# Rescheduling the second and third pipeline turns, the attention tail and the start of the final output stage across ACT, PE and DVE

A Trainium2 kernel in raw Bass, reviewed for correctness before it was run.

## The reference

~~~python
import numpy as np
import jax
import jax.numpy as jnp
def _softmax(x, axis=-1):
    return jax.nn.softmax(x, axis=axis)
def _gelu(x):
    return jax.nn.gelu(x, approximate=True)
def _silu(x):
    return jax.nn.silu(x)
def _sigmoid(x):
    return jax.nn.sigmoid(x)
def _layernorm(x, axis=-1, eps=1e-05):
    m = jnp.mean(x, axis=axis, keepdims=True)
    v = jnp.var(x, axis=axis, keepdims=True)
    return (x - m) / jnp.sqrt(v + eps)
def _scatter_add(tgt, idx, src, axis=0):
    return tgt.at[idx].add(src)
def _segment_sum(src, seg, n):
    return jax.ops.segment_sum(src, seg, n)
kernel_name = 'mk_gnn_ffn_d1_gnn_r8_f3a2f8'
def setup_inputs(seed: int=0):
    np.random.seed(seed)
    _w = jnp.asarray
    def _rec_inputs():
        import jax
        import jax.numpy as jnp
        _gk = jax.random.key(seed)
        x = -0.0003713 + 1 * jax.random.normal(jax.random.fold_in(_gk, 1), (6250, 256), jnp.float32)
        _s = jax.random.randint(jax.random.fold_in(_gk, 2), (50000,), 0, 6250, jnp.int32)
        _d = jax.random.randint(jax.random.fold_in(_gk, 3), (50000,), 0, 6250, jnp.int32)
        _loop = jnp.arange(6250, dtype=jnp.int32)
        src = jnp.concatenate([_s, _d, _loop])
        dst = jnp.concatenate([_d, _s, _loop])
        _o = jnp.argsort(dst, stable=True)
        src = src[_o]
        dst = dst[_o]
        return (x, src, dst)
    x, src, dst = _rec_inputs()
    def _L0_gnn_setup():
        import jax, jax.numpy as jnp
        import numpy as np
        N = 6250
        E = 100000
        D_IN = 256
        D_H = 512
        D_OUT = 256
        key = jax.random.key(seed)
        ks = jax.random.split(key, 12)
        s = lambda d: 1.0 / np.sqrt(d)
        x = jax.random.normal(ks[0], (N, D_IN), dtype=jnp.float32)
        edge_index = jax.random.randint(ks[1], (2, E), 0, N, dtype=jnp.int64)
        W_rel = jax.random.uniform(ks[2], (D_IN, D_H), jnp.float32, -s(D_IN), s(D_IN))
        b_rel = jax.random.uniform(ks[3], (D_H,), jnp.float32, -s(D_IN), s(D_IN))
        W_root = jax.random.uniform(ks[4], (D_IN, D_H), jnp.float32, -s(D_IN), s(D_IN))
        W_ih = jax.random.uniform(ks[5], (4 * D_H, D_H), jnp.float32, -s(D_H), s(D_H))
        W_hh = jax.random.uniform(ks[6], (4 * D_H, D_H), jnp.float32, -s(D_H), s(D_H))
        b_ih = jax.random.uniform(ks[7], (4 * D_H,), jnp.float32, -s(D_H), s(D_H))
        b_hh = jax.random.uniform(ks[8], (4 * D_H,), jnp.float32, -s(D_H), s(D_H))
        W_fc = jax.random.uniform(ks[9], (D_H, D_OUT), jnp.float32, -s(D_H), s(D_H))
        b_fc = jax.random.uniform(ks[10], (D_OUT,), jnp.float32, -s(D_H), s(D_H))
        return {'x': x, 'edge_index': edge_index, 'W_rel': W_rel, 'b_rel': b_rel, 'W_root': W_root, 'W_ih': W_ih, 'W_hh': W_hh, 'b_ih': b_ih, 'b_hh': b_hh, 'W_fc': W_fc, 'b_fc': b_fc}
    _L0_gnn_all = _L0_gnn_setup()
    _L0_gnn_in = {k: v for k, v in _L0_gnn_all.items() if k in ('W_rel', 'b_rel', 'W_root', 'W_ih', 'W_hh', 'b_ih', 'b_hh', 'W_fc', 'b_fc')}
    del _L0_gnn_all
    def _L0_ffn_setup():
        import jax, jax.numpy as jnp
        import numpy as np
        DIM = 256
        H = 8
        D = 64
        G = 64
        INNER = H * D
        SCALE = D ** (-0.5)
        key = jax.random.key(seed)
        ks = jax.random.split(key, 12)
        B, N = (4, 2048)
        x = jax.random.normal(ks[0], (B, N, DIM), dtype=jnp.float32)
        s = lambda fan_in: 1.0 / np.sqrt(fan_in)
        W_fx = jax.random.normal(ks[1], (DIM, INNER), dtype=jnp.float32) * s(DIM)
        b_fx = jnp.zeros((INNER,), dtype=jnp.float32)
        W_x = jax.random.normal(ks[2], (DIM, INNER), dtype=jnp.float32) * s(DIM)
        b_x = jnp.zeros((INNER,), dtype=jnp.float32)
        A = jax.random.normal(ks[3], (G, D), dtype=jnp.float32)
        Q, _ = jnp.linalg.qr(A.T)
        W_slice = Q[:, :G].astype(jnp.float32)
        b_slice = jnp.zeros((G,), dtype=jnp.float32)
        W_q = jax.random.normal(ks[4], (D, D), dtype=jnp.float32) * s(D)
        W_k = jax.random.normal(ks[5], (D, D), dtype=jnp.float32) * s(D)
        W_v = jax.random.normal(ks[6], (D, D), dtype=jnp.float32) * s(D)
        W_out = jax.random.normal(ks[7], (INNER, DIM), dtype=jnp.float32) * s(INNER)
        b_out = jnp.zeros((DIM,), dtype=jnp.float32)
        temperature = jnp.ones((1, H, 1, 1), dtype=jnp.float32) * 0.5
        return {'x': x, 'W_fx': W_fx, 'b_fx': b_fx, 'W_x': W_x, 'b_x': b_x, 'W_slice': W_slice, 'b_slice': b_slice, 'W_q': W_q, 'W_k': W_k, 'W_v': W_v, 'W_out': W_out, 'b_out': b_out, 'temperature': temperature}
    _L0_ffn_all = _L0_ffn_setup()
    _L0_ffn_in = {k: v for k, v in _L0_ffn_all.items() if k in ('W_fx', 'b_fx', 'W_x', 'b_x', 'W_slice', 'b_slice', 'W_q', 'W_k', 'W_v', 'W_out', 'b_out', 'temperature')}
    del _L0_ffn_all
    return {'x': x, 'src': src, 'dst': dst, 'L0_gnn_W_rel': _L0_gnn_in['W_rel'], 'L0_gnn_b_rel': _L0_gnn_in['b_rel'], 'L0_gnn_W_root': _L0_gnn_in['W_root'], 'L0_gnn_W_ih': _L0_gnn_in['W_ih'], 'L0_gnn_W_hh': _L0_gnn_in['W_hh'], 'L0_gnn_b_ih': _L0_gnn_in['b_ih'], 'L0_gnn_b_hh': _L0_gnn_in['b_hh'], 'L0_gnn_W_fc': _L0_gnn_in['W_fc'], 'L0_gnn_b_fc': _L0_gnn_in['b_fc'], 'L0_ffn_W_fx': _L0_ffn_in['W_fx'], 'L0_ffn_b_fx': _L0_ffn_in['b_fx'], 'L0_ffn_W_x': _L0_ffn_in['W_x'], 'L0_ffn_b_x': _L0_ffn_in['b_x'], 'L0_ffn_W_slice': _L0_ffn_in['W_slice'], 'L0_ffn_b_slice': _L0_ffn_in['b_slice'], 'L0_ffn_W_q': _L0_ffn_in['W_q'], 'L0_ffn_W_k': _L0_ffn_in['W_k'], 'L0_ffn_W_v': _L0_ffn_in['W_v'], 'L0_ffn_W_out': _L0_ffn_in['W_out'], 'L0_ffn_b_out': _L0_ffn_in['b_out'], 'L0_ffn_temperature': _L0_ffn_in['temperature']}
def reference(x, src, dst, L0_gnn_W_rel, L0_gnn_b_rel, L0_gnn_W_root, L0_gnn_W_ih, L0_gnn_W_hh, L0_gnn_b_ih, L0_gnn_b_hh, L0_gnn_W_fc, L0_gnn_b_fc, L0_ffn_W_fx, L0_ffn_b_fx, L0_ffn_W_x, L0_ffn_b_x, L0_ffn_W_slice, L0_ffn_b_slice, L0_ffn_W_q, L0_ffn_W_k, L0_ffn_W_v, L0_ffn_W_out, L0_ffn_b_out, L0_ffn_temperature):
    import jax
    import jax.numpy as jnp
    def _L0_gnn_ref(x, edge_index, W_rel, b_rel, W_root, W_ih, W_hh, b_ih, b_hh, W_fc, b_fc):
        import jax, jax.numpy as jnp
        import numpy as np
        N = 6250
        E = 100000
        D_IN = 256
        D_H = 512
        D_OUT = 256
        src, dst = (edge_index[0], edge_index[1])
        agg = jax.ops.segment_sum(x[src], dst, num_segments=N)
        h = jax.nn.relu(agg @ W_rel + b_rel + x @ W_root)
        gates = h @ W_ih.T + b_ih + b_hh
        i, f, g, o = jnp.split(gates, 4, axis=-1)
        c = jax.nn.sigmoid(i) * jnp.tanh(g)
        h_lstm = jax.nn.sigmoid(o) * jnp.tanh(c)
        return h_lstm @ W_fc + b_fc
    def _L0_ffn_ref(x, W_fx, b_fx, W_x, b_x, W_slice, b_slice, W_q, W_k, W_v, W_out, b_out, temperature):
        import jax, jax.numpy as jnp
        import numpy as np
        DIM = 256
        H = 8
        D = 64
        G = 64
        INNER = H * D
        SCALE = D ** (-0.5)
        B, N, _ = x.shape
        fx_mid = (x @ W_fx + b_fx).reshape(B, N, H, D).transpose(0, 2, 1, 3)
        x_mid = (x @ W_x + b_x).reshape(B, N, H, D).transpose(0, 2, 1, 3)
        temp = jnp.clip(temperature, 0.1, 5.0)
        slice_weights = jax.nn.softmax((x_mid @ W_slice + b_slice) / temp, axis=-1)
        slice_norm = slice_weights.sum(axis=2)
        slice_token = jnp.einsum('bhnc,bhng->bhgc', fx_mid, slice_weights)
        slice_token = slice_token / (slice_norm[..., None] + 1e-05)
        q = slice_token @ W_q
        k = slice_token @ W_k
        v = slice_token @ W_v
        attn = jax.nn.softmax(jnp.einsum('bhgc,bhkc->bhgk', q, k) * SCALE, axis=-1)
        out_slice = jnp.einsum('bhgk,bhkc->bhgc', attn, v)
        out_x = jnp.einsum('bhgc,bhng->bhnc', out_slice, slice_weights)
        out_x = out_x.transpose(0, 2, 1, 3).reshape(B, N, INNER)
        return out_x @ W_out + b_out
    edge_index = jnp.stack([src, dst])
    x = x + _L0_gnn_ref(_layernorm(x, axis=-1), edge_index, L0_gnn_W_rel, L0_gnn_b_rel, L0_gnn_W_root, L0_gnn_W_ih, L0_gnn_W_hh, L0_gnn_b_ih, L0_gnn_b_hh, L0_gnn_W_fc, L0_gnn_b_fc)
    x = x + _L0_ffn_ref(_layernorm(x, axis=-1)[None], L0_ffn_W_fx, L0_ffn_b_fx, L0_ffn_W_x, L0_ffn_b_x, L0_ffn_W_slice, L0_ffn_b_slice, L0_ffn_W_q, L0_ffn_W_k, L0_ffn_W_v, L0_ffn_W_out, L0_ffn_b_out, L0_ffn_temperature)[0]
    return x
_drawn_inputs = setup_inputs
def setup_inputs(seed=0):
    import zlib
    import numpy as np
    out = dict(_drawn_inputs(seed))
    spreads = {'L0_ffn_b_fx': (0.0, 0.1),
     'L0_ffn_b_x': (0.0, 0.8),
     'L0_ffn_b_slice': (0.0, 2.0),
     'L0_ffn_b_out': (0.0, 0.1),
     'L0_ffn_temperature': (0.5, 0.6)}
    factors = {'L0_gnn_b_rel': 8.0,
     'L0_gnn_b_ih': 8.0,
     'L0_gnn_b_hh': 8.0,
     'L0_ffn_W_x': 8.0,
     'L0_ffn_W_slice': 8.0,
     'L0_ffn_W_q': 8.0,
     'L0_ffn_W_k': 8.0}
    for name, (base, spread) in spreads.items():
        noise = np.random.default_rng([zlib.crc32(name.encode()), seed]).standard_normal(out[name].shape)
        drawn = base * np.exp(spread * noise) if base else spread * noise
        out[name] = jnp.asarray(drawn.astype(out[name].dtype))
    for name, factor in factors.items():
        out[name] = (out[name] * factor).astype(out[name].dtype)
    return out
~~~

## The kernel before

This version passed the check below.

Parts that the change does not touch are left out, as marked.

~~~python
from contextlib import ExitStack
import concourse.bass as bass
from concourse import mybir
F32 = mybir.dt.float32
F32R = mybir.dt.float32r
F16 = mybir.dt.float16
I32 = mybir.dt.int32
ALU = mybir.AluOpType
ACT = mybir.ActivationFunctionType
AX = mybir.AxisListType
ds = bass.ds
P = 128
EPS = 1e-5
def build_program(nc, a, out):
    N, C = a["x"].shape
    (E,) = a["src"].shape
    HID = a["W_rel"].shape[1]
    G = a["W_slice"].shape[1]
    D = a["W_slice"].shape[0]
    H = a["temperature"].shape[1]
    HG = H * G
    WN = 125
    NW = N // WN
    NP = NW // 2
    CH = 18
    HALF = CH // 2
    CAP = CH * P
    ROUNDS = -(-E // CAP)
    GW = 5
    NG = NW // GW
    EP = max(E + CAP, ROUNDS * CAP)
    ER = E // WN
    NOWHERE = 8191
    KT = HID // P
    CT = C // P
    GATES = (0, 2, 3)
    MT = 3 * KT
    SCALE = float(D) ** -0.5
    FB = 4
    FN = NP // FB
# ... lines 41 to 43 left out
    RP = N // P
    LR = 4
    NCH = RP // LR
    REST = N - RP * P
    assert NCH * LR == RP
    with ExitStack() as ctx:
        def sb(name, shape, dt=F32):
            return ctx.enter_context(nc.sbuf_tensor(name, shape, dt))
        def sem(name):
            return ctx.enter_context(nc.semaphore(name))
        def dram(name, shape, dt):
            return nc.dram_tensor(name, shape, dt).ap()
# ... lines 56 to 163 left out
        fsw_h, fsw_l = ([w[:, k * 1024:k * 1024 + 2 * KT * WN] for k in range(FB)] for w in (wih_hf, wih_lf))
        v_h, v_l = (w[:, FB * 1024:(FB + 1) * 1024].rearrange("p (j c) -> p j c", c=C) for w in (wih_hf, wih_lf))
        ps = ctx.enter_context(nc.psum_tensor("ps", [P, 8, 512], F32))
        SUM_A, SUM_B, XA, XX, HA, HB, TOK = 0, 1, 2, 3, 4, 5, 6
        gen_bank = (SUM_A, SUM_B, XA, XX, HA)
        f_bank = (TOK, TOK + 1, HA, HB)
        xx16 = ps[:, XX, :].bitcast(F16).rearrange("p (h q n) -> p h q n", h=2, q=2)
        ld_edges, ld_pads, ld_tab = sem("ld_edges"), sem("ld_pads"), sem("ld_tab")
        ld_small, ld_w1, ld_wih, ld_wx, ld_wfc = (sem(n) for n in ("ld_small", "ld_w1", "ld_wih", "ld_wx", "ld_wfc"))
        ld_rows = sem("ld_rows")
        ln_in = [sem(f"ln_in{k}") for k in range(3)]
        ln_out = [sem(f"ln_out{k}") for k in range(2)]
        consts, dve_step, act_step, pe_step, pool_step = (
            sem(n) for n in ("consts", "dve_step", "act_step", "pe_step", "pool_step"))
        pads_set, plan_m, plan_pw, plan_row, plan_cnt, plan_t, plan_done = (
            sem(n) for n in ("pads_set", "plan_m", "plan_pw", "plan_row", "plan_cnt", "plan_t", "plan_done"))
        ln_var, ln_sd, ln_rstd, ln_x, ln_hi = (
            sem(n) for n in ("ln_var", "ln_sd", "ln_rstd", "ln_x", "ln_hi"))
        ln_lo = [sem(f"ln_lo{k}") for k in range(2)]
        w1_free, wprep_t, wprep_h, wprep_l, wxt_t, wxt_c, wxs_m, wxs_c, bx_set, bx_m, w_ready = (
            sem(n) for n in ("w1_free", "wprep_t", "wprep_h", "wprep_l", "wxt_t", "wxt_c", "wxs_m", "wxs_c",
                             "bx_set", "bx_m", "w_ready"))
        tok_zero = sem("tok_zero")
        gather_go = sem("gather_go")
        gen_idx, gen_rel, gen_hot, gen_mm, gen_zero, gen_high, gen_sum, gen_st = (
            sem(n) for n in ("gen_idx", "gen_rel", "gen_hot", "gen_mm", "gen_zero", "gen_high", "gen_sum", "gen_st"))
        gen_rows = [sem(f"gen_rows{k}") for k in range(3)]
        idx_in = [sem(f"idx_in{e}") for e in range(2)]
        rel_done = [sem(f"rel_done{e}") for e in range(2)]
        hot_done = [sem(f"hot_done{e}") for e in range(2)]
        rows_in = [[sem(f"rows_in{e}{k}") for k in range(2)] for e in range(2)]
        half_used = [sem(f"half_used{e}") for e in range(2)]
        sum_done = [sem(f"sum_done{e}") for e in range(2)]
        agg_done = [sem(f"agg_done{e}") for e in range(2)]
# ... lines 198 to 208 left out
            sem(n) for n in ("lg_mm", "lg_sub", "lg_exp", "sm_step", "sw_done", "norm_add", "sw_hi", "sw_lo"))
        swt_mm, swt_done, swt_st, tok_mm = sem("swt_mm"), sem("swt_done"), sem("swt_st"), sem("tok_mm")
        ld_att, att_pe, att_v, att_a = sem("ld_att"), sem("att_pe"), sem("att_v"), sem("att_a")
        f_in = [sem(f"f_in{k}") for k in range(FB)]
        f_res = [sem(f"f_res{k}") for k in range(FB)]
        f_st = [sem(f"f_st{k}") for k in range(FB)]
        f_hi = [sem(f"f_hi{k}") for k in range(FB)]
        f_lo = [sem(f"f_lo{k}") for k in range(FB)]
        f_mm = [sem(f"f_mm{k}") for k in range(FB)]
        f_out = [sem(f"f_out{k}") for k in range(FB)]
        gen_add = sem("gen_add")
        low_out = [sem(f"low_out{e}") for e in range(2)]
        V_TKS, V_TOKENS, V_TOKT, V_QKV, ATT_SUB, V_ATT, V_ATTT, V_OST, V_VLO = 1, 7, 8, 11, 13, 16, 17, 18, 20
        PE_V = 8
        block = ctx.enter_context(nc.Block())
        def pair_rows(t, p, width):
            return t[ds(p * (2 * WN), 2 * WN), :].rearrange("(e n) c -> n e c", n=WN)
        PARTS = ((0, 112), (112, WN))
        def turns(turn):
            turn(0, True, False, False, True)
            turn(1, True, True, False, True)
            return (2, NP - 1)
        def last_turns(turn):
            turn(NP - 1, True, True, True, False)
            turn(NP, False, True, True, False)
            turn(NP + 1, False, False, True, False)
        def three(eng, dst, wh, wl, xh, xl, first, last):
            eng.matmul(dst, wh, xh, start=first, stop=False)
            eng.matmul(dst, wh, xl, start=False, stop=False)
            return eng.matmul(dst, wl, xh, start=False, stop=last)
        @block.sync
        def _(sp):
            sp.dma_start(srcp[0:E].rearrange("(a b) -> a b", b=ER), a["src"].rearrange("(a b) -> a b", b=ER)).then_inc(ld_edges, 16)
            sp.dma_start(dstp[0:E].rearrange("(a b) -> a b", b=ER), a["dst"].rearrange("(a b) -> a b", b=ER)).then_inc(ld_edges, 16)
# ... lines 243 to 310 left out
            def edges(p, e):
# ... lines 312 to 317 left out
                load_edges(base, e, idx_in[e])
            def turn(t, gather, gnn, ffn, ahead):
                if gather:
                    if not (isinstance(t, int) and t == 0):
# ... lines 322 to 344 left out
            edges(0, 1)
            sp.wait_ge(w1_free, 2)
            for q in range(2):
                if q:
                    sp.wait_ge(wprep_t, MT // 2)
                for n in range(q * MT // 2, (q + 1) * MT // 2):
                    f, g = n // 3, GATES[n % 3]
                    r = g * HID + f * P
                    s = n % (MT // 2)
                    sp.dma_start(raw[:, s * HID:(s + 1) * HID], a["W_ih"][r:r + P, :]).then_inc(ld_wih, 16)
            sp.wait_ge(wprep_t, MT)
            sp.dma_start(raw[:, 0:KT * C].rearrange("p (k n) -> p k n", n=C),
                         a["W_fc"].rearrange("(k p) n -> p k n", p=P)).then_inc(ld_wfc, 16)
# ... lines 358 to 398 left out
        NCONST = 8
# ... lines 400 to 475 left out
        def _(act):
# ... lines 477 to 483 left out
            for k in range(NCH + 1):
# ... lines 485 to 496 left out
                if 2 <= k < NCH:
                    act.wait_ge(ln_out[q], 16 * (k // 2))
                act.activation(lt[q if k < NCH else 2][0:n, 0:rows, 0:C], ln[q][0:n, 0:rows, :], ACT.Copy).then_inc(ln_hi, 1)
            act.wait_ge(ld_w1, 32)
            act.activation(w1_h[:, :, :], raw[:, 0:4 * HID].rearrange("p (k n) -> p k n", n=HID), ACT.Copy).then_inc(w1_free, 1)
            act.wait_ge(wxs_c, 2)
            act.activation(wxs_h[:, :, :], sw[:, :, :], ACT.Copy).then_inc(wprep_h, 1)
            for n in range(MT):
                act.wait_ge(wprep_t, n + 1)
                act.activation(wih_h[:, :, n, :], ps[:, XA + n % 2, :].rearrange("p (k m) -> p k m", m=P),
                               ACT.Copy).then_inc(wprep_h, 1)
            act.wait_ge(ld_wfc, 16)
            act.activation(wfc_h[:, :, :], raw[:, 0:KT * C].rearrange("p (k n) -> p k n", n=C), ACT.Copy,
                           scale=0.5).then_inc(wprep_h, 1)
            def split_x(p):
                act.wait_ge(xt_done, p + 1)
                act.activation(valid(at_h[:, :, :]), bank_valid(XA), ACT.Copy).then_inc(xsplit_a, 1)
                for q, x in enumerate((xt_h, xt_l)):
                    for hh in range(CT):
                        act.activation(x[:, hh, :].rearrange("p (e n) -> p e n", n=P)[:, :, 0:WN],
                                       xx16[:, hh, q, :].rearrange("p (e n) -> p e n", n=P)[:, :, 0:WN],
                                       ACT.Copy).then_inc(xsplit_a, 1)
            def dev_x2(p):
                act.wait_ge(var_done, 2 * p + 2)
                act.activation(sd[0:WN, 0, 0:2], mv[0:WN, 0, 0:2, 1], ACT.Sqrt, bias=eps[0:WN, :]).then_inc(sd_done, 1)
            def norm_x2(p):
# ... lines 523 to 528 left out
                after(act, tok_mm, p)
                act.activation(x2_h[0:WN, :, :], x2[0:WN, :, :], ACT.Copy).then_inc(x2_hi, 1)
            def relu_h(p, q):
                if q == 0:
# ... lines 533 to 537 left out
                act.wait_ge(h_act, KT * p + 2 * q + 2)
                act.activation(h_h[:, 2 * q:2 * q + 2, :], hf[:, 2 * q:2 * q + 2, :], ACT.Copy).then_inc(h_hi, 1)
            def split_x2t(p):
                act.wait_ge(x2t_mm, p + 1)
                act.activation(valid(x2t_h[:, :, :]), bank_valid(XX), ACT.Copy).then_inc(x2t_hi, 1)
            def gates(p, first, end):
                for n in range(first, end):
                    f, g = n // 3, n % 3
                    act.wait_ge(gate_mm, MT // 2 * p + n // 2 + 1)
                    if n == 0:
                        after(act, cell_out, KT * p)
# ... lines 549 to 554 left out
            def copy_swt(p, e):
                act.wait_ge(swt_mm, 2 * p + e + 1)
                act.activation(swt[:, e, :, :], bank_valid(XA + e), ACT.Copy).then_inc(swt_done, 1)
            def high_hl(p, q):
                if q == 0:
                    after(act, y_mm, p)
                act.wait_ge(cell_out, KT * p + 2 * q + 2)
                act.activation(hl_h[:, 2 * q:2 * q + 2, :], hf[:, 2 * q:2 * q + 2, :], ACT.Copy).then_inc(hl_hi, 1)
            def turn(t, gather, gnn, ffn, ahead):
                if gnn:
                    split_x(t - 1)
# ... lines 566 to 583 left out
                if ffn:
                    p = t - 2
                    act.wait_ge(sw_done, p + 1)
                    after(act, tok_mm, p)
                    act.activation(sw_h[0:WN, :, :], sw[0:WN, :, :], ACT.Copy).then_inc(sw_hi, 1)
                if gnn:
                    tanh_c(t - 1, 2)
# ... lines 591 to 596 left out
                if gnn:
                    high_hl(t - 1, 1)
                if ffn:
                    p = t - 2
                    copy_swt(p, 1)
                    act.wait_ge(swt_done, 2 * p + 2)
                    act.dma_start(swt_d[ds(p, 1)].rearrange("a p n -> p (a n)"),
                                  swt[:, :, :, :].rearrange("p e j n -> p (e j n)")).then_inc(swt_st, 16)
            lo, hi = turns(turn)
            with act.Fori(lo, hi) as t:
                turn(t, True, True, True, True)
            last_turns(turn)
            act.wait_ge(att_v, ATT_SUB)
            act.activation(att[:, :], att[:, :], ACT.Exp, scale=SCALE).then_inc(att_a, 1)
            act.wait_ge(att_pe, PE_V)
            for b in range(2):
                act.activation(v_h[:, 2 * b:2 * b + 2, :], ps[:, 3 + b, :].rearrange("p (j c) -> p j c", c=C),
                               ACT.Copy).then_inc(att_a, 1)
            def f_high(n, k):
                act.wait_ge(f_in[k], 16 * n + 16)
                act.wait_ge(f_mm[k], n + 1)
                act.activation(fsw_h[k], fsw[k], ACT.Copy).then_inc(f_hi[k], 1)
            with act.Fori(0, FN) as n:
                for k in range(FB):
                    f_high(n, k)
            f_high(FN, 0)
        @block.tensor
        def _(pe):
            pe.wait_ge(consts, NCONST)
            pe.wait_ge(w_ready, 4)
            zeros = at_h[:, :, :].rearrange("p k n -> p (k n)")
            for b in (TOK, TOK + 1):
                pe.matmul(ps[:, b, :], zeros[:, 0:P], zeros, start=True, stop=False).then_inc(tok_zero, 1)
            pe.wait_ge(plan_m, 2)
            pe.matmul(ps[0:NW + 1, 0, 0:1], pick[0:WN, 0:NW + 1], ones[0:WN, 0:1], start=True, stop=True)
            pe.matmul(ps[0:1, 1, 0:1], col[0:WN, 0:1], ones[0:WN, 0:1], start=True, stop=True).then_inc(plan_pw, 1)
            pe.wait_ge(ld_wx, 16)
            for ct in range(CT):
                for j in range(KT):
                    last = pe.transpose(ps[:, XA + ct, j * P:(j + 1) * P], wx_raw[:, ct, j * P:(j + 1) * P], ident[:, :])
            last.then_inc(wxt_t, 1)
            pe.wait_ge(wxt_c, 2)
            wx4 = wxt.rearrange("p a b -> p (a b)").rearrange("p (c j n) -> p c j n", c=CT, j=KT)
            for h in (*range(0, H, 2), *range(1, H, 2)):
                u = (h % 2) * D
                if h == 1:
                    pe.wait_ge(pe_step, 1)
                for ct in range(CT):
                    pe.matmul(ps[:, HA + ct, h * G:(h + 1) * G], wx4[u:u + D, ct, h // 2, :], wsl[u:u + D, :],
# ... lines 646 to 648 left out
                if h == H - 2:
                    last.then_inc(pe_step, 1)
            last.then_inc(wxs_m, 1)
            pe.wait_ge(plan_cnt, 1)
            pe.transpose(ps[0:1, 1, 64:64 + NW + 1], col[0:NW + 1, 3:4], ident[0:NW + 1, 0:NW + 1]).then_inc(plan_t, 1)
            pe.wait_ge(plan_done, 2)
            general = pe.value_load(flag_i[0:1, 0:1], min_val=0, max_val=1)
            with pe.If(general):
                pe.sem_inc(gen_mm, 2)
                pe.wait_ge(wxs_c, 3)
                with pe.Fori(0, NG) as g:
                    pe.wait_ge(gen_sum, g * GW + 1)
# ... lines 661 to 676 left out
            for n in range(MT):
                s = n % (MT // 2)
                pe.wait_ge(ld_wih, 16 * (MT // 2) * (1 + n // (MT // 2)))
                if n < 2:
                    pe.wait_ge(wxs_c, 3)
                else:
                    pe.wait_ge(wprep_h, n)
                    pe.wait_ge(wprep_l, n)
                for k in range(KT):
                    last = pe.transpose(ps[:, XA + n % 2, k * P:(k + 1) * P], raw[:, s * HID + k * P:s * HID + (k + 1) * P],
                                        ident[:, :])
                last.then_inc(wprep_t, 1)
            def sums_of(p, e):
                pe.wait_ge(hot_done[e], p + 1)
# ... lines 691 to 732 left out
            def logits(p):
                pe.wait_ge(x2t_hi, p + 1)
                pe.wait_ge(x2t_lo, p + 1)
                for e in range(2):
# ... lines 737 to 741 left out
                    last.then_inc(lg_mm, 1)
            def cell_gates(p, n0, n1):
                if n0 == 0:
                    pe.wait_ge(h_hi, 2 * p + 2)
                    pe.wait_ge(h_lo, 2 * p + 2)
                for n in range(n0, n1):
                    s = n % 4
                    if n >= 4 and n % 2 == 0:
                        pe.wait_ge(gate_act, MT * p + n - 2)
                    dst = ps[:, HA + s // 2, (s % 2) * 256:(s % 2) * 256 + 256]
                    for k in range(KT):
# ... lines 753 to 756 left out
            def token_sums(p):
# ... lines 758 to 766 left out
                for hh in range(CT):
                    for e in range(2):
                        c = slice(hh * P, (hh + 1) * P)
                        for i, (wx, s) in enumerate(((x2_h, sw_h), (x2_h, sw_l), (x2_l, sw_h))):
                            end = isinstance(p, int) and p == NP - 1 and e == 1 and i == 2
                            last = pe.matmul(ps[:, TOK + hh, :], wx[0:WN, e, c], s[0:WN, e, :], start=False, stop=end,
                                             skip_group_check=not end)
                last.then_inc(tok_mm, 1)
            def out_layer(p, sums_before):
                pe.wait_ge(hl_hi, 2 * p + 2)
# ... lines 777 to 784 left out
            def turn(t, gather, gnn, ffn, ahead):
# ... lines 786 to 790 left out
                    graph_layer(t - 1)
                if gather:
                    sums_of(t, 0)
                if ffn:
                    transpose_x2(t - 2)
                if gnn:
                    if isinstance(t, int) and t == 1:
                        pe.wait_ge(wprep_h, MT + 2)
                        pe.wait_ge(wprep_l, MT + 2)
                    cell_gates(t - 1, 0, 4)
                if ffn:
                    logits(t - 2)
                if gather:
                    if ffn:
                        pe.wait_ge(x2_step, 4 * (t - 2) + 1)
                    sums_of(t, 1)
                if gnn:
                    cell_gates(t - 1, 4, MT)
                if ffn:
                    token_sums(t - 2)
            lo, hi = turns(turn)
            with pe.Fori(lo, hi) as t:
                turn(t, True, True, True, True)
            last_turns(turn)
            pe.wait_ge(norm_add, 2 * NP)
            for h in range(H):
                last = pe.matmul(ps[0:G, 0, h:h + 1], norm[0:WN, h * G:(h + 1) * G], ones[0:WN, 0:1], start=True, stop=True)
            last.then_inc(att_pe, 1)
            pe.wait_ge(ld_att, 16 * 6)
            pe.wait_ge(att_v, V_TKS)
            for h in range(H):
                c = slice(h * G, (h + 1) * G)
                for ct in range(CT):
                    last = pe.matmul(ps[0:G, 1, c], tks[:, ct, c], wfx[:, ct, c], start=(ct == 0), stop=(ct == CT - 1))
            last.then_inc(att_pe, 1)
            pe.wait_ge(att_v, V_TOKENS)
            for h in range(H):
                c = slice(h * G, (h + 1) * G)
                last = pe.transpose(ps[0:G, 2, c], tokens[:, c], ident[0:G, 0:G])
            last.then_inc(att_pe, 1)
            pe.wait_ge(att_v, V_TOKT)
            pe.matmul(ps[0:D, 3, :], wqkv[:, 0, :], tokt[:, :], start=True, stop=True)
            pe.matmul(ps[0:D, 4, :], wqkv[:, 1, :], tokt[:, :], start=True, stop=True)
            for h in range(H):
                c = slice(h * G, (h + 1) * G)
                last = pe.matmul(ps[0:G, 5, c], tokt[:, c], wqkv[:, 2, :], start=True, stop=True)
            last.then_inc(att_pe, 1)
            pe.wait_ge(att_v, V_QKV)
            for h in range(H):
                c = slice(h * G, (h + 1) * G)
                last = pe.matmul(ps[0:G, 0, c], qt[:, c], kt[:, c], start=True, stop=True)
            last.then_inc(att_pe, 1)
            pe.wait_ge(att_v, V_ATT)
            for h in range(H):
                c = slice(h * G, (h + 1) * G)
                last = pe.transpose(ps[0:G, 1, c], att[:, c], ident[0:G, 0:G])
            last.then_inc(att_pe, 1)
            pe.wait_ge(att_v, V_ATTT)
            for h in range(H):
                c = slice(h * G, (h + 1) * G)
                last = pe.matmul(ps[0:D, 2, c], vv[:, c], attt[:, c], start=True, stop=True)
            last.then_inc(att_pe, 1)
            pe.wait_ge(att_v, V_OST)
            for h in range(H):
                u, j = (h % 2) * G, h // 2
                last = pe.matmul(ps[u:u + G, 3 + j // 2, (j % 2) * C:(j % 2) * C + C], ost[:, h * G:(h + 1) * G],
                                 wout[:, h, :], start=True, stop=True, skip_group_check=True)
            last.then_inc(att_pe, 1)
            pe.wait_ge(att_a, 3)
            pe.wait_ge(att_v, V_VLO)
            for k in range(FB):
                pe.sem_inc(f_mm[k], 1)
            def f_mul(n, k):
                pe.wait_ge(f_hi[k], n + 1)
                pe.wait_ge(f_lo[k], n + 1)
                pe.wait_ge(f_out[k], n + 1)
                sh, sl = (x[k].rearrange("p (e j n) -> p e j n", e=2, j=KT) for x in (fsw_h, fsw_l))
                for e in range(2):
                    for j in range(KT):
                        last = three(pe, ps[0:WN, f_bank[k], e * C:(e + 1) * C], sh[:, e, j, :], sl[:, e, j, :],
                                     v_h[:, j, :], v_l[:, j, :], j == 0, j == KT - 1)
                last.then_inc(f_mm[k], 1)
            with pe.Fori(0, FN) as n:
                for k in range(FB):
# ... lines 875 to 877 left out
        def _(dve):
            steps = [0]
            def link(ins):
                steps[0] += 1
                ins.then_inc(dve_step, 1)
                dve.wait_ge(dve_step, steps[0])
            dve.wait_ge(consts, NCONST)
            dve.tensor_copy(ident16[:, :], ident[:, :]).then_inc(w_ready, 1)
            def ln_stats(k):
                n, rows = (P, LR) if k < NCH else (REST, 1)
                q = k % 2
                dve.wait_ge(ln_in[k % 3], 16 * (k // 3 + 1))
                for r in range(rows):
                    steps[0] += 1
                    dve.bn_stats(stats[0:n, q, r, :], lx[k % 3][0:n, r, :]).then_inc(dve_step, 1)
                dve.wait_ge(dve_step, steps[0])
                for r in range(rows):
                    last = dve.bn_aggr(mv[0:n, q, r, :], stats[0:n, q, r, :])
# ... lines 896 to 932 left out
            def bias_rows():
# ... lines 934 to 940 left out
                link(dve.tensor_copy(bxb, bxc.unsqueeze(2).to_broadcast([P, KT, P])))
                dve.wait_ge(wxt_t, 1)
                wx4 = wxt.rearrange("p a b -> p (a b)").rearrange("p (c n) -> p c n", c=CT)
                dve.tensor_copy(wx4, ps[:, XA:XA + 2, :]).then_inc(wxt_c, 2)
            def slice_weights():
                dve.wait_ge(wxs_m, 1)
                for ct in range(CT):
                    dve.tensor_tensor(sw[:, ct, :].rearrange("p (h g) -> p h g", g=G),
                                      ps[:, HA + ct, :].rearrange("p (h g) -> p h g", g=G),
                                      rtemp[:, :].unsqueeze(2).to_broadcast([P, H, G]), ALU.mult).then_inc(wxs_c, 1)
                b3 = biasx[:, :].rearrange("p (h g) -> p h g", g=G)
                link(dve.tensor_tensor(b3, ps[:, XA, :].rearrange("p (h g) -> p h g", g=G),
                                       bsl.unsqueeze(1).to_broadcast([P, H, G]), ALU.add))
                dve.tensor_tensor(b3, b3, rtemp[:, :].unsqueeze(2).to_broadcast([P, H, G]), ALU.mult).then_inc(wxs_c, 1)
                dve.wait_ge(wprep_h, 1)
                dve.wait_ge(wxs_c, 2)
                dve.tensor_tensor(wxs_l[:, :, :], sw[:, :, :], wxs_h[:, :, :].bitcast(F32), ALU.subtract).then_inc(wprep_l, 1)
            ln_stats(0)
            for k in range(NCH + 1):
# ... lines 960 to 987 left out
            with dve.If(general):
                dve.sem_inc(gen_sum, 1)
                with dve.Fori(0, NG) as g:
# ... lines 991 to 999 left out
                    for i, b in enumerate(gen_bank):
# ... lines 1001 to 1003 left out
                        dve.tensor_tensor(agg[0:WN, 0, :], agg[0:WN, 1, :], ps[0:WN, b, C:2 * C],
                                          ALU.add).then_inc(gen_sum, 1)
            def hots(p, e):
                dve.wait_ge(idx_in[e], 32 * p + 32)
                after(dve, sum_done[e], p)
                one_hots(e, e, wbase[:, ds(2 * p + e, 1)], rel_done[e], p + 1, hot_done[e])
            def add_halves(p, e):
                dve.wait_ge(sum_done[e], p + 1)
                after(dve, xt_done, p)
# ... lines 1013 to 1024 left out
            def split_x(p):
                dve.wait_ge(xsplit_a, 5 * p + 1)
                dve.tensor_tensor(valid(at_l[:, :, :]), bank_valid(XA), valid(at_h[:, :, :]).bitcast(F32),
                                  ALU.subtract).then_inc(xsplit_v, 1)
            def norm_x2(p):
                dve.wait_ge(y_mm, p + 1)
# ... lines 1031 to 1051 left out
            def low_x2(p):
                dve.wait_ge(x2_hi, p + 1)
                after(dve, tok_mm, p)
                dve.tensor_tensor(x2_l[0:WN, :, :], x2[0:WN, :, :], x2_h[0:WN, :, :].bitcast(F32),
                                  ALU.subtract).then_inc(x2_lo, 1)
            def low_h(p, q):
                dve.wait_ge(h_hi, 2 * p + q + 1)
                dve.tensor_tensor(h_l[:, 2 * q:2 * q + 2, :], hf[:, 2 * q:2 * q + 2, :],
                                  h_h[:, 2 * q:2 * q + 2, :].bitcast(F32), ALU.subtract).then_inc(h_lo, 1)
            def low_x2t(p):
                dve.wait_ge(x2t_hi, p + 1)
                dve.tensor_tensor(valid(x2t_l[:, :, :]), bank_valid(XX), valid(x2t_h[:, :, :]).bitcast(F32),
                                  ALU.subtract).then_inc(x2t_lo, 1)
            def heads(x):
                return x[0:WN, :, :].rearrange("p e (h g) -> p (e h) g", g=G)
            def softmax(p):
# ... lines 1068 to 1075 left out
                dve.tensor_tensor(heads(sw), heads(sw), mx8[0:WN, :].unsqueeze(2).to_broadcast([WN, 2 * H, G]),
                                  ALU.subtract).then_inc(lg_sub, 1)
            def softmax_end(p):
                dve.wait_ge(lg_exp, p + 1)
# ... lines 1080 to 1089 left out
            def low_sw(p):
                dve.wait_ge(sw_hi, p + 1)
                after(dve, tok_mm, p)
                dve.tensor_tensor(sw_l[0:WN, :, :], sw[0:WN, :, :], sw_h[0:WN, :, :].bitcast(F32),
                                  ALU.subtract).then_inc(sw_lo, 1)
            def cell_c(p, f):
                dve.wait_ge(gate_act, MT * p + 3 * f + 3)
                dve.scalar_tensor_tensor(out=gate[:, 0, f, :], in0=gate[:, 0, f, :], scalar=1.0, in1=gate[:, 1, f, :],
                                         op0=ALU.add, op1=ALU.mult).then_inc(cell_v, 1)
# ... lines 1099 to 1102 left out
            def low_hl(p, q):
# ... lines 1104 to 1106 left out
                dve.tensor_tensor(hl_l[:, 2 * q:2 * q + 2, :], hf[:, 2 * q:2 * q + 2, :],
                                  hl_h[:, 2 * q:2 * q + 2, :].bitcast(F32), ALU.subtract).then_inc(hl_lo, 1)
            def turn(t, gather, gnn, ffn, ahead):
                if gnn:
# ... lines 1111 to 1117 left out
                    low_x2(t - 2)
                if gather:
                    add_halves(t, 0)
                if ffn:
                    low_x2t(t - 2)
                if ahead:
                    hots(t + 1, 0)
                if gnn:
                    cell_c(t - 1, 0)
                    cell_o(t - 1, 0)
                if ffn:
                    softmax(t - 2)
                if gather:
                    add_halves(t, 1)
                if ahead:
                    hots(t + 1, 1)
                if gnn:
                    cell_c(t - 1, 1)
                if ffn:
                    softmax_end(t - 2)
                if gnn:
                    cell_o(t - 1, 1)
                    cell_c(t - 1, 2)
                if ffn:
                    low_sw(t - 2)
                if gnn:
                    cell_o(t - 1, 2)
                    cell_c(t - 1, 3)
                    cell_o(t - 1, 3)
                    low_hl(t - 1, 0)
                    low_hl(t - 1, 1)
            hots(0, 0)
            for n in range(MT):
                if n == MT // 2:
                    hots(0, 1)
                dve.wait_ge(wprep_h, n + 2)
                dve.tensor_tensor(wih_l[:, :, n, :], ps[:, XA + n % 2, :].rearrange("p (k m) -> p k m", m=P),
                                  wih_h[:, :, n, :].bitcast(F32), ALU.subtract).then_inc(wprep_l, 1)
            dve.wait_ge(wprep_h, MT + 2)
            dve.scalar_tensor_tensor(out=wfc_l[:, :, :], in0=raw[:, 0:KT * C].rearrange("p (k n) -> p k n", n=C),
                                     scalar=0.5, in1=wfc_h[:, :, :].bitcast(F32), op0=ALU.mult,
                                     op1=ALU.subtract).then_inc(wprep_l, 1)
            lo, hi = turns(turn)
            with dve.Fori(lo, hi) as t:
                turn(t, True, True, True, True)
            last_turns(turn)
            count = [0]
            def step(ins, wait=True):
                count[0] += 1
                ins.then_inc(att_v, 1)
                if wait:
                    dve.wait_ge(att_v, count[0])
            def hd(x):
                return x.rearrange("p (h g) -> p h g", h=H)
            def spread(x):
                return x.unsqueeze(2).to_broadcast([G, H, D])
            dve.wait_ge(tok_mm, NP)
            dve.wait_ge(sum_done[1], NP)
            step(dve.tensor_copy(tks, ps[:, TOK:TOK + 2, :]))
            assert count[0] == V_TKS
            dve.wait_ge(att_pe, 1)
            nc8, rn8, nr8 = mx8[0:G, 0:H], rs8[0:G, 0:H], sm8[0:G, 0:H]
            step(dve.tensor_scalar(nc8, ps[0:G, 0, 0:H], 1e-5, None, ALU.add))
            step(dve.reciprocal(rn8, nc8))
            step(dve.tensor_tensor(nr8, ps[0:G, 0, 0:H], rn8, ALU.mult))
            dve.wait_ge(ld_att, 16 * 6)
            step(dve.tensor_tensor(hd(tmp), hd(bfx), spread(nr8), ALU.mult))
            dve.wait_ge(att_pe, 2)
            step(dve.tensor_tensor(hd(tokens), hd(ps[0:G, 1, :]), spread(rn8), ALU.mult))
            step(dve.tensor_tensor(tokens, tokens, tmp, ALU.add))
            assert count[0] == V_TOKENS
            dve.wait_ge(att_pe, 3)
            step(dve.tensor_copy(tokt, ps[0:G, 2, :]))
            assert count[0] == V_TOKT
            dve.wait_ge(att_pe, 4)
            for x, b in ((qt, 3), (kt, 4), (vv, 5)):
                step(dve.tensor_copy(x, ps[0:G, b, :]), False)
            assert count[0] == V_QKV
            dve.wait_ge(att_pe, 5)
            step(dve.tensor_reduce(mx8[0:G, 0:H], hd(ps[0:G, 0, :]), AX.X, ALU.max))
            step(dve.tensor_tensor(hd(att), hd(ps[0:G, 0, :]), spread(mx8[0:G, 0:H]), ALU.subtract))
            assert count[0] == ATT_SUB
            dve.wait_ge(att_a, 1)
            step(dve.tensor_reduce(sm8[0:G, 0:H], hd(att), AX.X, ALU.add))
            step(dve.reciprocal(rs8[0:G, 0:H], sm8[0:G, 0:H]))
            step(dve.tensor_tensor(hd(att), hd(att), spread(rs8[0:G, 0:H]), ALU.mult))
            assert count[0] == V_ATT
            dve.wait_ge(att_pe, 6)
            step(dve.tensor_copy(attt, ps[0:G, 1, :]))
            assert count[0] == V_ATTT
            dve.wait_ge(att_pe, 7)
            step(dve.tensor_copy(ost, ps[0:G, 2, :]))
            assert count[0] == V_OST
            for b in range(2):
                dve.wait_ge(att_a, 2 + b)
                step(dve.tensor_tensor(v_l[:, 2 * b:2 * b + 2, :], ps[:, 3 + b, :].rearrange("p (j c) -> p j c", c=C),
                                       v_h[:, 2 * b:2 * b + 2, :].bitcast(F32), ALU.subtract), False)
            assert count[0] == V_VLO
            def f_low(n, k):
                dve.wait_ge(f_hi[k], n + 1)
                dve.tensor_tensor(fsw_l[k], fsw[k], fsw_h[k].bitcast(F32), ALU.subtract).then_inc(f_lo[k], 1)
            def f_add(n, k):
                dve.wait_ge(f_mm[k], n + 2)
                dve.wait_ge(f_res[k], 32 * n + 32)
                after(dve, f_st[k], 32 * n)
                dve.tensor_tensor(fo[k][0:WN], ps[0:WN, f_bank[k], :].rearrange("p (e c) -> p e c", e=2),
                                  fres[k][0:WN], ALU.add).then_inc(f_out[k], 1)
            for k in range(FB):
                dve.sem_inc(f_out[k], 1)
            def f_round(n):
                for k in range(FB):
                    f_low(n + (k + 1) // FB, (k + 1) % FB)
                    f_add(n, k)
            f_low(0, 0)
            f_round(0)
            with dve.Fori(1, FN) as n:
                f_round(n)
            f_add(FN, 0)
_INS = ["x", "src", "dst", "W_rel", "b_rel", "W_root", "W_ih", "b_ih", "b_hh", "W_fc", "b_fc",
        "W_fx", "b_fx", "W_x", "b_x", "W_slice", "b_slice", "W_q", "W_k", "W_v", "W_out", "b_out", "temperature"]
_GNN = ("W_rel", "b_rel", "W_root", "W_ih", "b_ih", "b_hh", "W_fc", "b_fc")
def kernel(**inputs):
    import numpy as np
    from concourse import bacc
    from concourse.bass_utils import run_bass_kernel_spmd
    nc = bacc.Bacc("TRN2", target_bir_lowering=False, num_devices=1)
    arrays, args = {}, {}
    for name in _INS:
# ... lines 1246 to 1248 left out
        args[name] = nc.dram_tensor(f"in_{name}", v.shape, mybir.dt.from_np(v.dtype), kind="ExternalInput").ap()
    out = nc.dram_tensor("out_x", inputs["x"].shape, F32, kind="ExternalOutput").ap()
# ... lines 1251 to 1254 left out
~~~

## The change

The change shortens the start and end of the pipeline. Turn 1, which has no FFN work, runs all its gate matmuls before the second window's sums, and turn 2 is peeled out of the loop. In the attention tail the query and key products are signalled apart from the value product, so logits start sooner and the value copy moves behind the softmax. ACT rounds the first four slice-weight tiles of the output stage before the attention exponent, and DVE forms the first low part earlier, so that work overlaps the attention chain. Unused semaphores are dropped.

~~~diff
--- before.py
+++ after.py
@@ -172,18 +172,17 @@
         ld_small, ld_w1, ld_wih, ld_wx, ld_wfc = (sem(n) for n in ("ld_small", "ld_w1", "ld_wih", "ld_wx", "ld_wfc"))
         ld_rows = sem("ld_rows")
         ln_in = [sem(f"ln_in{k}") for k in range(3)]
         ln_out = [sem(f"ln_out{k}") for k in range(2)]
-        consts, dve_step, act_step, pe_step, pool_step = (
-            sem(n) for n in ("consts", "dve_step", "act_step", "pe_step", "pool_step"))
+        consts, dve_step, pe_step, pool_step = (
+            sem(n) for n in ("consts", "dve_step", "pe_step", "pool_step"))
         pads_set, plan_m, plan_pw, plan_row, plan_cnt, plan_t, plan_done = (
             sem(n) for n in ("pads_set", "plan_m", "plan_pw", "plan_row", "plan_cnt", "plan_t", "plan_done"))
         ln_var, ln_sd, ln_rstd, ln_x, ln_hi = (
             sem(n) for n in ("ln_var", "ln_sd", "ln_rstd", "ln_x", "ln_hi"))
         ln_lo = [sem(f"ln_lo{k}") for k in range(2)]
-        w1_free, wprep_t, wprep_h, wprep_l, wxt_t, wxt_c, wxs_m, wxs_c, bx_set, bx_m, w_ready = (
-            sem(n) for n in ("w1_free", "wprep_t", "wprep_h", "wprep_l", "wxt_t", "wxt_c", "wxs_m", "wxs_c",
-                             "bx_set", "bx_m", "w_ready"))
+        w1_free, wprep_t, wprep_h, wprep_l, wxt_t, wxt_c, wxs_m, wxs_c, w_ready = (
+            sem(n) for n in ("w1_free", "wprep_t", "wprep_h", "wprep_l", "wxt_t", "wxt_c", "wxs_m", "wxs_c", "w_ready"))
         tok_zero = sem("tok_zero")
         gather_go = sem("gather_go")
         gen_idx, gen_rel, gen_hot, gen_mm, gen_zero, gen_high, gen_sum, gen_st = (
             sem(n) for n in ("gen_idx", "gen_rel", "gen_hot", "gen_mm", "gen_zero", "gen_high", "gen_sum", "gen_st"))
@@ -217,18 +216,19 @@
         f_mm = [sem(f"f_mm{k}") for k in range(FB)]
         f_out = [sem(f"f_out{k}") for k in range(FB)]
         gen_add = sem("gen_add")
         low_out = [sem(f"low_out{e}") for e in range(2)]
-        V_TKS, V_TOKENS, V_TOKT, V_QKV, ATT_SUB, V_ATT, V_ATTT, V_OST, V_VLO = 1, 7, 8, 11, 13, 16, 17, 18, 20
-        PE_V = 8
+        V_TKS, V_TOKENS, V_TOKT, V_QK, ATT_SUB, V_ATT, V_V, V_ATTT, V_OST, V_VLO = 1, 7, 8, 10, 12, 15, 16, 17, 18, 20
+        PE_V = 9
         block = ctx.enter_context(nc.Block())
         def pair_rows(t, p, width):
             return t[ds(p * (2 * WN), 2 * WN), :].rearrange("(e n) c -> n e c", n=WN)
         PARTS = ((0, 112), (112, WN))
         def turns(turn):
             turn(0, True, False, False, True)
             turn(1, True, True, False, True)
-            return (2, NP - 1)
+            turn(2, True, True, True, True)
+            return (3, NP - 1)
         def last_turns(turn):
             turn(NP - 1, True, True, True, False)
             turn(NP, False, True, True, False)
             turn(NP + 1, False, False, True, False)
@@ -605,19 +605,22 @@
             lo, hi = turns(turn)
             with act.Fori(lo, hi) as t:
                 turn(t, True, True, True, True)
             last_turns(turn)
+            def f_high(n, k):
+                act.wait_ge(f_in[k], 16 * n + 16)
+                act.wait_ge(f_mm[k], n + 1)
+                act.activation(fsw_h[k], fsw[k], ACT.Copy).then_inc(f_hi[k], 1)
+            act.wait_ge(tok_mm, NP)
+            for k in range(FB):
+                f_high(0, k)
             act.wait_ge(att_v, ATT_SUB)
             act.activation(att[:, :], att[:, :], ACT.Exp, scale=SCALE).then_inc(att_a, 1)
             act.wait_ge(att_pe, PE_V)
             for b in range(2):
                 act.activation(v_h[:, 2 * b:2 * b + 2, :], ps[:, 3 + b, :].rearrange("p (j c) -> p j c", c=C),
                                ACT.Copy).then_inc(att_a, 1)
-            def f_high(n, k):
-                act.wait_ge(f_in[k], 16 * n + 16)
-                act.wait_ge(f_mm[k], n + 1)
-                act.activation(fsw_h[k], fsw[k], ACT.Copy).then_inc(f_hi[k], 1)
-            with act.Fori(0, FN) as n:
+            with act.Fori(1, FN) as n:
                 for k in range(FB):
                     f_high(n, k)
             f_high(FN, 0)
         @block.tensor
@@ -799,13 +802,15 @@
                         pe.wait_ge(wprep_l, MT + 2)
                     cell_gates(t - 1, 0, 4)
                 if ffn:
                     logits(t - 2)
+                if gnn and not ffn:
+                    cell_gates(t - 1, 4, MT)
                 if gather:
                     if ffn:
                         pe.wait_ge(x2_step, 4 * (t - 2) + 1)
                     sums_of(t, 1)
-                if gnn:
+                if gnn and ffn:
                     cell_gates(t - 1, 4, MT)
                 if ffn:
                     token_sums(t - 2)
             lo, hi = turns(turn)
@@ -829,14 +834,14 @@
                 last = pe.transpose(ps[0:G, 2, c], tokens[:, c], ident[0:G, 0:G])
             last.then_inc(att_pe, 1)
             pe.wait_ge(att_v, V_TOKT)
             pe.matmul(ps[0:D, 3, :], wqkv[:, 0, :], tokt[:, :], start=True, stop=True)
-            pe.matmul(ps[0:D, 4, :], wqkv[:, 1, :], tokt[:, :], start=True, stop=True)
+            pe.matmul(ps[0:D, 4, :], wqkv[:, 1, :], tokt[:, :], start=True, stop=True).then_inc(att_pe, 1)
             for h in range(H):
                 c = slice(h * G, (h + 1) * G)
                 last = pe.matmul(ps[0:G, 5, c], tokt[:, c], wqkv[:, 2, :], start=True, stop=True)
             last.then_inc(att_pe, 1)
-            pe.wait_ge(att_v, V_QKV)
+            pe.wait_ge(att_v, V_QK)
             for h in range(H):
                 c = slice(h * G, (h + 1) * G)
                 last = pe.matmul(ps[0:G, 0, c], qt[:, c], kt[:, c], start=True, stop=True)
             last.then_inc(att_pe, 1)
@@ -1126,12 +1131,13 @@
                     cell_c(t - 1, 0)
                     cell_o(t - 1, 0)
                 if ffn:
                     softmax(t - 2)
-                if gather:
-                    add_halves(t, 1)
-                if ahead:
-                    hots(t + 1, 1)
+                if not (gnn and not ffn):
+                    if gather:
+                        add_halves(t, 1)
+                    if ahead:
+                        hots(t + 1, 1)
                 if gnn:
                     cell_c(t - 1, 1)
                 if ffn:
                     softmax_end(t - 2)
@@ -1145,8 +1151,11 @@
                     cell_c(t - 1, 3)
                     cell_o(t - 1, 3)
                     low_hl(t - 1, 0)
                     low_hl(t - 1, 1)
+                if gnn and not ffn:
+                    add_halves(t, 1)
+                    hots(t + 1, 1)
             hots(0, 0)
             for n in range(MT):
                 if n == MT // 2:
                     hots(0, 1)
@@ -1160,8 +1169,11 @@
             lo, hi = turns(turn)
             with dve.Fori(lo, hi) as t:
                 turn(t, True, True, True, True)
             last_turns(turn)
+            def f_low(n, k):
+                dve.wait_ge(f_hi[k], n + 1)
+                dve.tensor_tensor(fsw_l[k], fsw[k], fsw_h[k].bitcast(F32), ALU.subtract).then_inc(f_lo[k], 1)
             count = [0]
             def step(ins, wait=True):
                 count[0] += 1
                 ins.then_inc(att_v, 1)
@@ -1189,34 +1201,34 @@
             dve.wait_ge(att_pe, 3)
             step(dve.tensor_copy(tokt, ps[0:G, 2, :]))
             assert count[0] == V_TOKT
             dve.wait_ge(att_pe, 4)
-            for x, b in ((qt, 3), (kt, 4), (vv, 5)):
+            for x, b in ((qt, 3), (kt, 4)):
                 step(dve.tensor_copy(x, ps[0:G, b, :]), False)
-            assert count[0] == V_QKV
-            dve.wait_ge(att_pe, 5)
+            assert count[0] == V_QK
+            dve.wait_ge(att_pe, 6)
             step(dve.tensor_reduce(mx8[0:G, 0:H], hd(ps[0:G, 0, :]), AX.X, ALU.max))
             step(dve.tensor_tensor(hd(att), hd(ps[0:G, 0, :]), spread(mx8[0:G, 0:H]), ALU.subtract))
             assert count[0] == ATT_SUB
             dve.wait_ge(att_a, 1)
             step(dve.tensor_reduce(sm8[0:G, 0:H], hd(att), AX.X, ALU.add))
             step(dve.reciprocal(rs8[0:G, 0:H], sm8[0:G, 0:H]))
             step(dve.tensor_tensor(hd(att), hd(att), spread(rs8[0:G, 0:H]), ALU.mult))
             assert count[0] == V_ATT
-            dve.wait_ge(att_pe, 6)
+            step(dve.tensor_copy(vv, ps[0:G, 5, :]), False)
+            assert count[0] == V_V
+            dve.wait_ge(att_pe, 7)
             step(dve.tensor_copy(attt, ps[0:G, 1, :]))
             assert count[0] == V_ATTT
-            dve.wait_ge(att_pe, 7)
+            dve.wait_ge(att_pe, 8)
             step(dve.tensor_copy(ost, ps[0:G, 2, :]))
             assert count[0] == V_OST
+            f_low(0, 0)
             for b in range(2):
                 dve.wait_ge(att_a, 2 + b)
                 step(dve.tensor_tensor(v_l[:, 2 * b:2 * b + 2, :], ps[:, 3 + b, :].rearrange("p (j c) -> p j c", c=C),
                                        v_h[:, 2 * b:2 * b + 2, :].bitcast(F32), ALU.subtract), False)
             assert count[0] == V_VLO
-            def f_low(n, k):
-                dve.wait_ge(f_hi[k], n + 1)
-                dve.tensor_tensor(fsw_l[k], fsw[k], fsw_h[k].bitcast(F32), ALU.subtract).then_inc(f_lo[k], 1)
             def f_add(n, k):
                 dve.wait_ge(f_mm[k], n + 2)
                 dve.wait_ge(f_res[k], 32 * n + 32)
                 after(dve, f_st[k], 32 * n)
@@ -1227,9 +1239,8 @@
             def f_round(n):
                 for k in range(FB):
                     f_low(n + (k + 1) // FB, (k + 1) % FB)
                     f_add(n, k)
-            f_low(0, 0)
             f_round(0)
             with dve.Fori(1, FN) as n:
                 f_round(n)
             f_add(FN, 0)
~~~

## The check

The check is the build for the chip, then a run in the instruction-level simulator with its race detector on. The run must end, and the outputs must be finite and agree with the reference within bounds. The ways it can end:

A. it passes
B. a data race: two accesses to the same memory (SBUF, PSUM or DRAM) that nothing orders, a PSUM bank conflict among them
C. a semaphore race: a wait that different increments can meet, or an increment or clear that is not ordered with a wait and can change what the wait sees
D. deadlock or hang: instructions wait on each other for ever, whether the build finds the cycle, the simulator stops, or the run times out
E. NaN or inf turns up in an output or on the way
F. wrong values: finite, but they differ from the reference by more than the check allows
G. a read of memory that was never written or still holds another tile's data, or an access out of bounds
H. the build refuses the kernel: no space, an operand or instruction that the hardware rules do not allow, or a check of the builder such as low-precision accumulation
I. the chip stops the program with an error

## The review, before the run

Sizes: N=6250 and WN=125 give NW=50 and NP=25. With FB=4, FN=6. KT=4 and MT=12.

**Start of the output stage (least trusted).** ACT now runs `f_high(0, k)` for k=0..3 after `act.wait_ge(tok_mm, NP)` and before `act.wait_ge(att_v, ATT_SUB)`. The body of `f_high` is unchanged and holds `act.wait_ge(f_mm[k], n + 1)`, so at n=0 ACT needs f_mm[0] >= 1.

The only increments of `f_mm` are on PE. One is the credit `pe.sem_inc(f_mm[k], 1)`. The other is `last.then_inc(f_mm[k], 1)` in `f_mul`, which comes after the credit in PE's program order. No second credit can hide in the omitted lines. `f_add` waits `f_mm[k], n + 2`, which protects the bank only if exactly one credit precedes `f_mul(0, k)`.

The credit stands behind `pe.wait_ge(att_a, 3)` and `pe.wait_ge(att_v, V_VLO)`, and no hunk touches those lines. The hunk offsets between the two tensor edits and the next DVE edit agree with that.

Tracing the three engines:
- ACT stops at f_mm[0] >= 1 with att_a = 0. The exponent that makes it 1 is the instruction after the four `f_high` calls.
- DVE reaches step 12 (`ATT_SUB`) and stops at `dve.wait_ge(att_a, 1)`, so att_v stays at 12.
- PE issues the logits (att_pe = 6) and stops at `pe.wait_ge(att_v, V_ATT)`, which needs 15. It never reaches `att_a, 3` or the credit.

This is a closed cycle: ACT waits for PE, PE for DVE, DVE for ACT. Before the change ACT did the exponent and both `v_h` copies first, so att_a reached 3 and the credit came. The new `tok_mm` wait orders the reuse of `wih_hf` but does not replace the credit.

**Attention counts.** These are correct apart from that cycle.
- DVE steps: 1 tks, 4 nr8, 7 tokens, 8 tokt, 10 qt and kt, 12 subtract, 15 softmax, 16 vv, 17 attt, 18 ost, 20 v_l. Every assert matches.
- PE increments: 1 norm, 2 tokens, 3 transpose, 4 q and k, 5 v, 6 logits, 7 att transpose, 8 out_slice, 9 V. DVE's waits 4, 6, 7 and 8 match, and so does `PE_V = 9`.
- The vv copy reads bank 5 after att_pe >= 6, so the value product is complete. PE writes bank 1 meanwhile, and PE reads vv only after att_v >= 17.
- The new lifetime of vv lies inside the old one, so no alias is added.

**Turn 1 reorder.** PE runs `cell_gates(0, 4, MT)` before `sums_of(1, 1)`. DVE moves `add_halves(1, 1)` and `hots(2, 1)` to the end of the turn, so it serves `cell_c` without waiting for the late sum. Only turn 1 has `gnn and not ffn`, so the unguarded calls run once and the moved block is skipped once. Gates use banks 4 and 5, while the sums use the SUM banks. `hots(1, 1)` still comes from turn 0, and turn 2's work follows the delayed add. This is safe.

**Peeled turn 2.** The shared `turns` helper returns (3, 24), and trips 3..23 follow the peeled turn. Turns 24, 25 and 26 remain in `last_turns`, so no pair is lost or repeated. With p = 0 no earlier pair needs a wait.

**DVE low part.** `f_low(0, 0)` moves before the `v_l` steps and was removed before `f_round(0)`, so f_lo[0] is counted once. It depends on ACT's `f_high`, not on `v_h`.

**ACT trips.** `Fori(1, FN)` plus the four early calls plus `f_high(FN, 0)` give 25 tiles, as before.

**Build.** The removed `act_step`, `bx_set` and `bx_m` have no visible use. A use in an omitted line is a small risk. Numerics and shapes are unchanged.

Chances: A 2%, B 1%, C 1%, D 94%, E 0%, F 0%, G 1%, H 1%, I 0%.

Forecast: D

## The result

The version deadlocked.

~~~text
DeadlockException: Deadlock detected!
simulate(): machine quiescent with 46 timeline(s) still parked — deadlock:
  core 0 I-1765: parked on SemWait { wait: SyncWait { sync_type: semaphore, id: 236, ant_name: Some("f_mm0"), wait_mode: sem_ge_imm, wait_value: Some(1), wait_reg: None }, receive_overhead_ns: 8 }
  core 0 I-1767: parked on DeviceAcquire { device: Engine { engine: Activation, component: WAIT_STAGE }, role: OTHER, parts: DeviceParts { mask: 65535, mode: 0 } }
  core 0 I-3855: parked on DeviceAcquire { device: Engine { engine: PE, component: WAIT_STAGE }, role: OTHER, parts: DeviceParts { mask: 65535, mode: 0 } }
  core 0 I-3855: parked on SemWait { wait: SyncWait { sync_type: semaphore, id: 214, ant_name: Some("att_v"), wait_mode: sem_ge_imm, wait_value: Some(15), wait_reg: None }, receive_overhead_ns: 29 }
  core 0 I-3856: parked on DeviceAcquire { device: Engine { engine: PE, component: WAIT_STAGE }, role: OTHER, parts: DeviceParts { mask: 65535, mode: 0 } }
  core 0 I-3857: parked on DeviceAcquire { device: Engine { engine: PE, component: WAIT_STAGE }, role: OTHER, parts: DeviceParts { mask: 65535, mode: 0 } }
  core 0 I-3858: parked on DeviceAcquire { device: Engine { engine: PE, component: WAIT_STAGE }, role: OTHER, parts: DeviceParts { mask: 65535, mode: 0 } }
  core 0 I-3859: parked on DeviceAcquire { device: Engine { engine: PE, component: WAIT_STAGE }, role: OTHER, parts: DeviceParts { mask: 65535, mode: 0 } }
  core 0 I-3860: parked on DeviceAcquire { device: Engine { engine: PE, component: WAIT_STAGE }, role: OTHER, parts: DeviceParts { mask: 65535, mode: 0 } }
  core 0 I-3861: parked on DeviceAcquire { device: Engine { engine: PE, component: WAIT_STAGE }, role: OTHER, parts: DeviceParts { mask: 65535, mode: 0 } }
  core 0 I-3862: parked on DeviceAcquire { device: Engine { engine: PE, component: WAIT_STAGE }, role: OTHER, parts: DeviceParts { mask: 65535, mode: 0 } }
  core 0 I-3868: parked on DeviceAcquire { device: Engine { engine: PE, component: ISSUE_QUEUE }, role: OTHER, parts: DeviceParts { mask: 65535, mode: 0 } }
  core 0 I-5401: parked on SemWait { wait: SyncWait { sync_type: semaphore, id: 215, ant_name: Some("att_a"), wait_mode: sem_ge_imm, wait_valu
~~~

## The repair

A later version passed the same check. Against the failing version:

~~~diff
--- before.py
+++ after.py
@@ -811,18 +811,20 @@
                     sums_of(t, 1)
                 if gnn and ffn:
                     cell_gates(t - 1, 4, MT)
                 if ffn:
                     token_sums(t - 2)
             lo, hi = turns(turn)
             with pe.Fori(lo, hi) as t:
                 turn(t, True, True, True, True)
             last_turns(turn)
+            for k in range(FB):
+                pe.sem_inc(f_mm[k], 1)
             pe.wait_ge(norm_add, 2 * NP)
             for h in range(H):
                 last = pe.matmul(ps[0:G, 0, h:h + 1], norm[0:WN, h * G:(h + 1) * G], ones[0:WN, 0:1], start=True, stop=True)
             last.then_inc(att_pe, 1)
             pe.wait_ge(ld_att, 16 * 6)
             pe.wait_ge(att_v, V_TKS)
             for h in range(H):
                 c = slice(h * G, (h + 1) * G)
                 for ct in range(CT):
@@ -857,20 +859,18 @@
             last.then_inc(att_pe, 1)
             pe.wait_ge(att_v, V_OST)
             for h in range(H):
                 u, j = (h % 2) * G, h // 2
                 last = pe.matmul(ps[u:u + G, 3 + j // 2, (j % 2) * C:(j % 2) * C + C], ost[:, h * G:(h + 1) * G],
                                  wout[:, h, :], start=True, stop=True, skip_group_check=True)
             last.then_inc(att_pe, 1)
             pe.wait_ge(att_a, 3)
             pe.wait_ge(att_v, V_VLO)
-            for k in range(FB):
-                pe.sem_inc(f_mm[k], 1)
             def f_mul(n, k):
                 pe.wait_ge(f_hi[k], n + 1)
                 pe.wait_ge(f_lo[k], n + 1)
                 pe.wait_ge(f_out[k], n + 1)
                 sh, sl = (x[k].rearrange("p (e j n) -> p e j n", e=2, j=KT) for x in (fsw_h, fsw_l))
                 for e in range(2):
                     for j in range(KT):
                         last = three(pe, ps[0:WN, f_bank[k], e * C:(e + 1) * C], sh[:, e, j, :], sl[:, e, j, :],
                                      v_h[:, j, :], v_l[:, j, :], j == 0, j == KT - 1)
~~~

## Which parts matter

Each of these was run through the same check:

- only the part of the repair at lines 866 to 867 (from `for k in range(FB):`) of the failing version: deadlocked, as before

## Why

The fault is an order among three engines in the attention tail. The moved lines on ACT close a circle with lines that stayed where they were.

**ACT.** After `last_turns(turn)` it runs `act.wait_ge(tok_mm, NP)` and then `f_high(0, k)` for the four values of k. The body of `f_high` waits first on `f_in[k]` and then with `act.wait_ge(f_mm[k], n + 1)`, so for n=0, k=0 it needs f_mm0 to reach 1. Only after all four calls come `act.wait_ge(att_v, ATT_SUB)` and the Exp activation that gives `att_a` its first increment.

**DVE.** It counts twelve steps on `att_v`, up to `assert count[0] == ATT_SUB`. The next line is `dve.wait_ge(att_a, 1)`. The three softmax steps that take `att_v` to `V_ATT` = 15 follow that wait.

**PE.** It issues the q·k products and then meets `pe.wait_ge(att_v, V_ATT)`. Much further down come `pe.wait_ge(att_a, 3)`, `pe.wait_ge(att_v, V_VLO)` and only then the credit `pe.sem_inc(f_mm[k], 1)`. The other increment of `f_mm`, in `f_mul`, comes later still.

So ACT waits for a credit that PE holds behind its wait for 15. PE waits for steps that DVE holds behind its wait on `att_a`. DVE waits for an Exp that ACT holds behind the credit.

The message shows two of these waits whole: `f_mm0` with value 1, and `att_v` with value 15. It also shows a third instruction parked on `att_a`, but the text stops before the value and names no engine. By the code it is DVE's wait for 1, the only `att_a` wait reachable at that point. I-3855 stands in the list twice, on the `att_v` wait and on WAIT_STAGE; the other entries shown on WAIT_STAGE and ISSUE_QUEUE are instructions queued behind the blocked ones.

Before the change ACT did Exp and the two `v_h` copies first. That let DVE and PE finish the tail and issue the credit without anything further from ACT.

**The repair.** It moves the credit on PE from behind `V_VLO` to directly after `last_turns(turn)`, ahead of every wait of the attention tail. ACT can then pass `f_high`, reach Exp and release DVE and PE.

This is a cure, not a silenced check. The credit stood for "the old contents of `wih_hf` are no longer needed". That meaning now rests on `act.wait_ge(tok_mm, NP)`, which the failing version already had: the last `token_sums` follows the last `cell_gates` in PE's order. PE still meets `att_a, 3` and `V_VLO` before the first `f_mul`, so `v_h`, `v_l` and the banks stay protected. The repaired version passed with the race detector on.

The added lines are the part that cures. The deletion at lines 866 to 867 alone deadlocked as before, and by the code it leaves `f_mul` as the only increment, which is itself behind `f_hi`. The deletion is still needed for the count. With both credits, `f_mm[k]` would stand at 2 before `f_mul(0, k)`, and `f_add(0, k)`, which waits for `n + 2`, could read its bank too early. That combination was not run.

The regrouping of turn 1, the peeled turn 2, the split of the value product, the `vv` copy and the removed semaphores have nothing to do with the fault. The early `f_low(0, 0)` is not in the circle that the message shows, but with the credit in its old place it closes a second one: it waits for `f_hi[0]`, which needs the credit, and the credit needs the `v_l` steps that now follow `f_low(0, 0)`. All of these changes stand in the version that passed, where the credit comes early. Moving the four `f_high` calls back behind the `v_h` copies would, by the code, break the first circle but not the second, unless `f_low(0, 0)` also went back behind the `v_l` steps; neither was run.

## On a chip

Yes: the three waits depend on each other in the program itself, so no timing can satisfy them, and the execute would hang until its timeout. This rests on the code and on the Trainium skill's page "Debugging Trainium Hangs", which lists an unsatisfiable set of semaphore waits first among the causes of kernel hangs; no chip run is shown.

## The review in hindsight

The forecast was right, and the cause named agrees with the waits that the tool reported. The deciding step was to ask who increments the semaphore that the moved ACT lines wait on: "The credit stands behind `pe.wait_ge(att_a, 3)` and `pe.wait_ge(att_v, V_VLO)`, and no hunk touches those lines." Following the three engines from there gave the exact values later seen in the message, f_mm0 at 1 and att_v at 15.

The review also closed the chance of a hidden credit in omitted lines, by way of `f_add`'s wait for `n + 2`. Its remark that the `tok_mm` wait covers the reuse of `wih_hf` but does not replace the credit is what the repair confirms.

Two small flaws. On the low part the review says that `f_low(0, 0)` depends on ACT's `f_high`, but it does not follow that to the credit, which stands behind the `v_l` steps that `f_low(0, 0)` now precedes. And for the peeled turn 2, "With p = 0 no earlier pair needs a wait" holds only for its FFN work. The graph work of that turn is pair 1 and the gather is pair 2, and both do follow earlier pairs. Nothing hung on this last point, since the peeled turn is in the version that passed.

## What to carry to other kernels

When work is moved earlier on one engine, list every wait inside the moved body and find the increment that meets each of them, including one-time credits issued on another engine. Then check that this increment does not sit behind a wait that needs something now placed after the moved work. If a credit is moved to match, move it and do not copy it, keep the later waits that count from it correct, and make sure another wait still carries the ordering it stood for.
